# A change to a kernel

A Trainium2 kernel in raw Bass. Each change is traced through the code before it is run; then its result is given, and at the end why.

## The inputs

From the reference program:

~~~python
kernel_name = 'mk_gnn_resnorm_d4_gnn_r16_839b92'
~~~

The reference program's inputs, by name, type and shape:

~~~text
x: float32 [6250, 256]
src: int32 [106250]
dst: int32 [106250]
edge_weight: float32 [106250]
L0_gnn_w_self: float32 [256, 256]
L0_gnn_w_neigh: float32 [256, 256]
L1_gnn_W1: float32 [3, 256, 256]
L1_gnn_b1: float32 [3, 256]
L1_gnn_W2: float32 [3, 256, 256]
L1_gnn_b2: float32 [3, 256]
L1_gnn_eps: float32 [3]
L1_gnn_gamma: float32 [3, 256]
L1_gnn_beta: float32 [3, 256]
L2_gnn_W_gc: float32 [256, 256]
L2_gnn_b_gc: float32 [256]
L2_gnn_W_res: float32 [256, 256]
L2_gnn_b_res: float32 [256]
L2_gnn_Wg: float32 [256, 64]
L2_gnn_bg: float32 [64]
L2_gnn_w1: float32 [64, 256, 512]
L2_gnn_b1: float32 [64, 512]
L2_gnn_w2: float32 [64, 512, 256]
L2_gnn_b2: float32 [64, 256]
L2_gnn_gamma: float32 [256]
L2_gnn_beta: float32 [256]
L3_gnn_weight: float32 [256, 256]
L3_gnn_learnable_diag: float32 [256]
L3_gnn_bias: float32 [256]
~~~

## The kernel

This version passes the check below. Parts that the changes do not touch are left out, as marked.

~~~python
import itertools
import concourse.bass as bass
from concourse import mybir
from contextlib import ExitStack
N = 6250
E = 106250
D = 256
P = 128
NT = -(-N // P)
LAST = N - (NT - 1) * P
NPAD = NT * P
QT = 4
# ... lines 13 to 19 left out
NCH = (-(-((E + (P - 1) * NT) // P) // HALF) | 1) * HALF
# ... lines 21 to 24 left out
PASSES = 6
# ... lines 26 to 37 left out
def general(nc, ctx, a, out, PS):
# ... lines 39 to 44 left out
    def sem(name):
        s = ctx.enter_context(nc.semaphore(f"general_{name}"))
        numbers.append(s.num)
        return s
# ... lines 49 to 55 left out
    X = sb("X", NT * D)
    Hb = sb("Hb", NT * D)
    ACC = sb("ACC", NT * D)
    ring = sb("ring", 4 * QW)
    pick = sb("pick", 2 * QW)
    REC = sb("REC", NCH * 4)
# ... lines 62 to 92 left out
    def bank(b, w=512, off=0):
        return PS[:, b * 512 + off:b * 512 + off + w]
    Z = ring[:, 0:2 * QW]
# ... lines 96 to 167 left out
    s_ys = [sem(f"expert_outputs{j}_stored") for j in range(MB)]
# ... lines 169 to 212 left out
    class Steps:
        def __init__(self, e, s):
            self.e, self.s, self.at, self.n, self.alone = e, s, 0, 0, False
        def link(self, ins):
            ins.then_inc(self.s, 1)
            self.at = self.at + 1
            self.n += 1
            wait(self.e, self.s, self.at) if self.alone else self.e.wait_ge(self.s, self.at)
            self.alone = False
# ... lines 222 to 225 left out
        def sync(self):
            self.e.wait_ge(self.s, self.at)
# ... lines 228 to 235 left out
        last = NT - (NQ - 1) * QT
# ... lines 237 to 254 left out
    def at(buf, c, w=1):
# ... lines 256 to 361 left out
    def expert_scalar(act, S, normalise):
# ... lines 363 to 389 left out
        for q, nt, _ in groups(act):
            normalise("bn", q, nt, part(X, q, nt)).then_inc(s_fin, 1)
    def expert_vector(dve, V, statistics):
# ... lines 393 to 407 left out
        v.tensor_tensor(RT[:, 0:NT], second, best, ALU.subtract).then_inc(s_gap, 1)
# ... lines 409 to 472 left out
        for q, nt, _ in groups(dve):
            acc = tiles(part(ACC, q, nt), nt)
            v.tensor_tensor(acc, acc, vec(3, nt), ALU.subtract).then_inc(s_cen, 1)
# ... lines 476 to 490 left out
    def general_sp(sp):
# ... lines 492 to 527 left out
        sp.dma_start(X[0:LAST, (NT - 1) * D:NT * D], a["x"][(NT - 1) * P:N, :]).then_inc(s_x, 16)
# ... lines 529 to 581 left out
        for j in range(2):
            sp.wait_ge(s_win[j], 16 * ROUND * sum(LOTS) // 2)
# ... lines 584 to 593 left out
    def general_pool(pool):
# ... lines 595 to 623 left out
        def lot_round(k, i):
            r = i * 2 + sum(LOTS[:k])
            for b in range(2):
                if not (fixed(r) and r == 0):
                    wait(pool, s_win[b], (i + sum(LOTS[:k]) // 2) * (16 * ROUND))
                src = pend[:, (r + b) * W:(r + b + 1) * W] if fixed(r) else pend[:, DS((r + b) * W, W)]
                pool.dma_start(LOT[:, b * W:(b + 1) * W], src).then_inc(s_lot[b], 16)
            for b in range(2):
                wait(pool, s_lot[b], (i + sum(LOTS[:k]) // 2) * 16 + 16)
# ... lines 633 to 817 left out
    def general_act(act):
        S = Steps(act, s_act)
# ... lines 820 to 895 left out
        def late(k, q, nt):
            if k in (0, 5):
                normalise(k, q, nt, part(X, q, nt)).then_inc(s_fin, 1)
# ... lines 899 to 931 left out
    def general_dve(dve):
        V = Steps(dve, s_dve)
# ... lines 934 to 936 left out
        v.memset(X[:, (NT - 1) * D:NT * D], 0.0).then_inc(s_clean, 1)
# ... lines 938 to 1002 left out
        A = Steps(dve, s_sorta)
# ... lines 1004 to 1081 left out
        def consume(k, q, nt):
            dve.wait_ge(s_mm, q + NQ * k + 1)
            if k == 4:
# ... lines 1085 to 1087 left out
                v.tensor_copy(at(Hb, q * (QT * NE), nt * NE), bank(6, nt * NE)).then_inc(s_lgc, 1)
# ... lines 1089 to 1174 left out
GT = WT // GC
# ... lines 1176 to 1183 left out
DENSE_PASSES = (1, 2, 3, 4)
# ... lines 1185 to 1188 left out
HELD_IN = {1: DENSE, 2: sorted(DENSE + LATE), 3: sorted(DENSE + LATE), 4: sorted(DENSE + LATE4)}
STORED_AT = {t: i for i, t in enumerate(DENSE + LATE)}
NS = len(STORED_AT)
DBASE = [sum(len(HELD_IN[j]) for j in DENSE_PASSES if j < k) for k in range(PASSES)]
SPARSE = [[t for t in range(NT) if t not in (HELD_IN[k] if k in DENSE_PASSES else WEIGHTED[k])] for k in range(PASSES)]
GROUPS = [GT * len(SPARSE[k]) for k in range(PASSES)]
GBASE = [sum(GROUPS[:k]) for k in range(PASSES + 1)]
DSTEPS = {k: GT * (len(SPARSE[k]) - 2) for k in DENSE_PASSES}
# ... lines 1197 to 1205 left out
BINNED = [(0, t) for t in DENSE] + [(1 if j < SORTED1 else 3, t) for j, t in enumerate(SORT_LATER)]
BIN_AT = [APART * i for i in range(ND)] + [3 + SORT_APART[1] * i for i in range(SORTED1)] + [3 + SORT_APART[3] * i for i in range(NT - ND - SORTED1)]
BUILT = [(0, t) for t in DENSE] + [(1, t) for t in LATE] + [(5, t) for t in WEIGHTED[5]]
# ... lines 1209 to 1223 left out
HEAD_AT = [x for x, n in enumerate(HEAD_PACE) for _ in range(n)]
assert len(HEAD_AT) == HEAD
AW = max(b - a for a, b in zip(QB, QB[1:])) * P // 4
XB = sorted({b for a, e in zip(QB, QB[1:]) for b in (a, (a + e + 1) // 2)} | {NT})
XN = len(XB) - 1
XA = 3
XW = max(b - a for a, b in zip(XB, XB[1:])) * P
RP = 2 * D
HST = RP + 2
PL = NT * HST
HNB = 3
LASTP = 2
PLANE_AT = [0, D]
RBG = -(-NT // 3)
# ... lines 1238 to 1244 left out
OFFSETS = [dict(Z=1, T=2, L=3, A=4, F=5, Q=6, F2=7, N=8, R=9, S=10)] + \
    [dict(O=-1, Z=1, T=2, H=3, L=4, F=5, Q=6, F2=7, R=8, S=9)] * 2 + \
    [dict(O=-1, Z=1, T=2, H=3, L=4, X=4, F=5, Q=6, F2=7, Q2=8, F3=9, N=9, R=10, S=11)] + \
    [dict(O=-1, Z=1, T=2, L=4, F=5, GT=6, G=8, LG=9), dict(Z=1, T=2, L=3, F=4, Q=5, F2=6, N=7)]
STEPS = [GROUPS[k] + max(9, *OFFSETS[k].values()) for k in range(PASSES)]
def dense_step(k, b):
    return (b - HEAD) * DSTEPS[k] // (len(HELD_IN[k]) * NT - HEAD) if b >= HEAD else -1
def widened_at(k, e):
    i, x = divmod(e, XN)
# ... lines 1254 to 1257 left out
def freed_at(k, q):
    i, n = divmod(q, QN)
    return widened_at(k, i * XN + max(x for x in range(XN) if XB[x] < QB[n + 1]))
def _sequence(k):
    due = [(GT * j + GT - 1, 1, q, "sparse", j) for j, q in enumerate(SPARSE[k])]
    if k in DENSE_PASSES:
        due += [(dense_step(k, (i + 1) * NT - 1), 0, q, "dense", i) for i, q in enumerate(HELD_IN[k])]
        ends, step = [], 0
        while due:
            ready = [d for d in due if d[0] <= step]
            if ready and (not ends or step >= ends[-1][0] + 2):
                first = min(ready, key=lambda d: (d[0] + 2 * d[1], d[1]))
                assert step <= first[0] + 2 - (first[1] == 0)
                due.remove(first)
                ends.append((step, *first[2:]))
# ... lines 1273 to 1275 left out
    for i, q in enumerate(WEIGHTED[k]):
        last = BUILD_AT[BUILT.index((k, q))] + LASTB[k]
        ends.append((last + (2 - last) % GT, q, "weighted", i))
    assert len({e for e, *_ in ends}) == NT
    return sorted(ends)
SEQ = [_sequence(k) for k in range(PASSES)]
PLACE = [{tile: p for p, (_, tile, _, _) in enumerate(seq)} for seq in SEQ]
EVENTS = [{} for _ in range(PASSES)]
for _k in range(PASSES):
    for _p, (_e, _t, _, _) in enumerate(SEQ[_k]):
        for _name, _o in OFFSETS[_k].items():
            EVENTS[_k].setdefault(_e + _o, []).append((_name, _p))
IN_ORDER = [next((t for t in range(NT) if PLACE[4][t] > p), NT) for p in range(NT)]
RANKED = [0]
while RANKED[-1] < NT:
    _p = len(RANKED) - 1
    RANKED.append(min(RANKED[-1] + 3, IN_ORDER[min(_p, NT) - 1] if _p else 0))
ROUNDS = len(RANKED) - 1
# ... lines 1294 to 1304 stand in the diff
FIN_5 = FIN_BN + NQ
LN_BN = 5 * NT
LN_5 = LN_BN + NQ
FIRST_ROWS = 30
HCH = 18
NHG = NCH // HCH
assert NHG * HCH == NCH
ONES_AT = {4 + 2 * h: h for h in range(NHG)}
COUNT_AT = {g + 2: h for g, h in ONES_AT.items()}
assert max(COUNT_AT) < GROUPS[2]
WIDEN = {}
REFILL = {}
for _k in DENSE_PASSES:
    for _e in range(len(HELD_IN[_k]) * XN):
        WIDEN.setdefault(widened_at(_k, _e), []).append((_k, _e))
    for _q in range(QA, len(HELD_IN[_k]) * QN):
        REFILL.setdefault(freed_at(_k, _q - QA), []).append((_k, _q))
def gnn(nc, a, out):
# ... lines 1323 to 1327 left out
    with ctx:
# ... lines 1329 to 1337 left out
        def sem(name):
            return fast.enter_context(nc.semaphore(name))
# ... lines 1340 to 1346 left out
        planes = [dram(f"planes{k}", (NPAD, RP)) if k in DENSE_PASSES else None for k in range(PASSES)]
# ... lines 1348 to 1352 left out
        HH = sb("HH", 3 * NT * D)
        ACC, Hb, X = (HH[:, n * NT * D:(n + 1) * NT * D] for n in range(3))
        ring = sb("ring", 4 * QW)
        pick = sb("pick", 2 * QW + 64)
        more = sb("more", RING * GC * (HST + P) - 4 * QW - 2 * QW - 64)
        def rounded(name, at, cols):
            return nc.alloc_sbuf_tensor_at(name, [P, cols], f32r, offset=base + 4 * at)
        WIDE_AT = -(-PL // 8) * 8
        BB = -(-(WIDE_AT + XA * XW) // 8) * 8
        PLANES = rounded("plane_rows", 0, PL)
        WIDE = rounded("wide_blocks", WIDE_AT, XA * XW)
        SLOTR = rounded("slot_rows", 3 * NT * D, RING * GC * HST)
        PICKR = rounded("slot_picks", 3 * NT * D + RING * GC * HST, RING * GC * P)
        REC = sb("REC", NCH * 4)
# ... lines 1367 to 1369 left out
        assert nc.sbuf_base == wv_at + 4 * WBUF * D
        TZ = sb("TZ", D)
# ... lines 1372 to 1374 left out
        HN = sb("HN", HNB * RP)
# ... lines 1376 to 1408 left out
        NEED = TZ[:, P:P + MCR].bitcast(i32)
        assert MC + 2 * MCR + NE <= 2 * D
        nchb, trii, onesl, real = TM1[:, 0:P], TM1[:, P:2 * P], TZ[:, 0:P], tri[:, LAST:LAST + 1]
# ... lines 1412 to 1446 left out
        s_fe = [sem(f"features{j}_stored") for j in range(2)]
        s_xf = sem("features_loaded")
        s_as = [sem(f"dense_tile{j}_stored") for j in range(2)]
        s_al = [sem(f"dense_part{j}_loaded") for j in range(QA)]
        s_ax = sem("dense_parts_widened")
# ... lines 1452 to 1457 stand in the diff
        s_hs = [sem(f"own_rows{j}_loaded") for j in range(2)]
        s_acc = [sem(f"second_outputs{j}_loaded") for j in range(len(ACC_PARTS) - 1)]
        s_pick = sem("pick_groups_built")
# ... lines 1461 to 1502 left out
        s_ys = [sem(f"expert_outputs{j}_stored") for j in range(MB)]
# ... lines 1504 to 1515 left out
        def bank(b, w=512, off=0):
            return PS[:, b * 512 + off:b * 512 + off + w]
        R = REC[:, 0:NCH * 3].bitcast(i32).rearrange("p (t f j) -> p t f j", t=NT, f=3)
# ... lines 1519 to 1522 left out
        def plane(n, t, w=D):
            return PLANES[:, t * HST + PLANE_AT[n]:t * HST + PLANE_AT[n] + w]
        PLANES3 = PLANES.rearrange("p (t d) -> p t d", t=NT)
        SLOT3 = SLOTR.rearrange("p (j d) -> p j d", d=HST)
        AB_AT = 3 * NT * D - QA * AW
        AB = [HH[:, AB_AT + j * AW:AB_AT + (j + 1) * AW].bitcast(u8) for j in range(QA)]
        FE = [HH[:, AB_AT - (j + 1) * D:AB_AT - j * D] for j in range(2)]
        XR = [HH[:, AB_AT - (j + 3) * D:AB_AT - (j + 2) * D] for j in range(3)]
        def new_row_at(m, w=D):
            return HN[:, m % HNB * RP:m % HNB * RP + w]
        def new_low_at(m):
            return HN[:, m % HNB * RP + D:(m % HNB + 1) * RP]
        OHW = HCH * P // 2 + HCH * NT // 2
        def ecols(n, dt=f32):
            v = HH[:, HB + n * EW:HB + (n + 1) * EW]
            return v.bitcast(dt) if dt != f32 else v
        HB = BB + 2 * NT * BC + 8 * WT + 3 * WT + OHW + NT + WT * BC * 5 // 2 + 2 * WT * WT + 8 * BC
        assert WT * (NT + WT) <= WT * BC * 5 // 2 + WT * WT
        SRCI, OHI = ecols(0, i32), ecols(2, i32)
        SHI, SLO = ecols(1), ecols(0)
        assert HB + 3 * EW <= AB_AT
        spot, limit = [0], [PL]
        def scratch(cols, dt=f32):
            v = HH[:, spot[0]:spot[0] + cols]
            spot[0] += cols
            assert spot[0] <= limit[0]
# ... lines 1549 to 1558 left out
        assert spot[0] <= NT * D
# ... lines 1560 to 1562 left out
        X0 = HH[:, spot[0]:spot[0] + NT * D]
        X0_AT = spot[0]
        assert X0_AT + NT * D <= PL
# ... lines 1566 to 1574 left out
        BS = [scratch(WT), scratch(WT), bank(7, WT, 256)] + [scratch(WT) for _ in range(6)]
# ... lines 1576 to 1593 left out
        ENDS = HH[:, S0 + NCH * 4:S0 + NCH * 4 + 8].bitcast(i32)
        ENDH = HH[:, S0 + NCH * 4 + 8:S0 + NCH * 4 + 16]
        GE = HH[:, S0 + NCH * 4 + 16:S0 + NCH * 4 + 16 + ENDB * NT].rearrange("p (b t) -> p b t", b=ENDB)
        PADW = 173
        PADT = [HH[:, S0 + NCH * 4 + 512 + n * PADW:S0 + NCH * 4 + 512 + (n + 1) * PADW].bitcast(i32) for n in range(2)]
        GROW = HH[:, S0 + NCH * 4 + 1024:S0 + NCH * 4 + 1024 + P].bitcast(i32)
        GLT = HH[:, S0 + NCH * 4 + 1024 + P:S0 + NCH * 4 + 1024 + 2 * P]
        RIDX = HH[:, S0 + NCH * 4 + 1536:S0 + NCH * 4 + 1537].bitcast(u32)
        LIM = HH[:, S0 + NCH * 4 + 1537:S0 + NCH * 4 + 1538]
        SLOT = ring[:, 0:SLOTS * RS].rearrange("p (j d) -> p j d", d=RS)
        def slot_row(k, slot, lo, w):
            if k in DENSE_PASSES:
                return SLOTR[:, slot * HST + lo:slot * HST + lo + w]
# ... lines 1607 to 1639 left out
        B5L = HH[:, 0:2 * NT * BC]
# ... lines 1641 to 1654 left out
        assert spot[0] <= NCH
        OWN5 = HH[:, BB + 2 * NT * BC + NCH:BB + 2 * NT * BC + NCH + NT * BC]
# ... lines 1657 to 1664 left out
        class Steps:
            def __init__(self, e, s):
                self.e, self.s, self.at, self.n, self.alone = e, s, 0, 0, False
            def link(self, ins):
                ins.then_inc(self.s, 1)
                self.at = self.at + 1
                self.n += 1
                wait(self.e, self.s, self.at) if self.alone else self.e.wait_ge(self.s, self.at)
                self.alone = False
            def loop(self, start, end, per):
                base, n = self.at, self.n
                with self.e.Fori(start, end) as i:
                    self.at = (i - start) * per + base if per else base
                    yield i
                assert self.n - n == per, (self.n - n, per)
                self.at = base + (end - start) * per
# ... lines 1681 to 1687 left out
        def at(buf, c, w=1):
# ... lines 1689 to 1695 left out
        def part(buf, q, nt):
            return at(buf, q * QW, nt * D)
        def tile(buf, q):
            return buf[:, q * D:(q + 1) * D]
# ... lines 1700 to 1708 left out
        def w_count(k):
            return 16 * sum(W_DMAS[:k + 1])
# ... lines 1711 to 1716 left out
        def sparse_before(k):
            return sum(len(SPARSE[j]) for j in range(k))
# ... lines 1719 to 1722 left out
            return j, GATHERED[j][1]
        def operands_before(k, t):
            return nth(k, PLACE[k][t]) + 1
# ... lines 1726 to 1732 stand in the diff
            return m % NT >= NT - LASTP
        def wait_planes(e, m, at=range(HNB)):
            for j in at:
                late = sum(by_pool(n) for n in range(j, m, HNB))
                early = len(range(j, m, HNB)) - late
                if early:
                    e.wait_ge(s_pl[j], 16 * early)
                if late:
                    e.wait_ge(s_pp[j], 16 * late)
        def nth(k, q):
            return k * NT + q
        def hid(k, q):
            return (k - 1) * NT + q
        def fin_count(k, q):
            return (FIN_5 if k == 5 else k * NT) + q
# ... lines 1748 to 1751 left out
        def small(at, k, p):
            return SM[:, at + nth(k, p) % 2:at + nth(k, p) % 2 + 1]
# ... lines 1754 to 1757 left out
        def lanes_at(g):
            free = range(DSTEPS[4], STEPS[4])
            made = 0
            for step in free:
                known = 2 * max([RANKED[p + 1] for p in range(NT) if SEQ[4][p][0] + OFFSETS[4]["LG"] < step] + [0])
# ... lines 1763 to 1767 left out
        def total(k, p, w=D):
            _, q, kind, i = SEQ[k][p]
            if kind == "dense":
                n = DBASE[k] + i
                return bank(5 + n % 2, w), s_dq, XN * (n + 1)
# ... lines 1773 to 1776 left out
        def tile_at(k, p):
            return SEQ[k][p][1]
        def events(k, g):
            return sorted(EVENTS[k].get(g, []), key=lambda e: (e[1], OFFSETS[k][e[0]]))
# ... lines 1781 to 1784 left out
        def build_step(k, g):
            return [(u, g - BUILD_AT[u]) for u, (of, _) in enumerate(BUILT) if of == k and 0 <= g - BUILD_AT[u] <= LASTB[k]]
        def weighted(u):
            return SUMMED.index(BUILT[u]) if BUILT[u] in SUMMED else None
        def pair_at(u, pos):
            own = BUILT[u][1] // 4
            return ([m for m in range(NB - 1) if m != own] + [NB - 1, own])[pos]
# ... lines 1792 to 1809 left out
        def x_tile(k, t):
            return tile(X0 if k == 0 else X, t)
        def hidden_bank(k, b):
            return bank(2, P, D + b * P) if k == 1 else bank(3, P, b * P)
        def layer_bank(k):
            return 4 if k in DENSE_PASSES else 2
        def bins_of(m):
            return [b for b in range(4 * m, 4 * m + 4) if b < NT]
        def weighted_pairs(f):
            return sum(weighted(n // NB) is not None for n in range(max(f, 0)))
        def bin_step(k, g):
            return [(b, SHORT.get(g - BIN_AT[b], -1) if k == 0 else g - BIN_AT[b])
                    for b, (of, _) in enumerate(BINNED) if of == k and 0 <= g - BIN_AT[b] <= 11]
# ... lines 1823 to 1829 stand in the diff
            found = []
            for n in sorted(numbers):
                if found and found[-1][1] == n:
                    found[-1][1] = n + 1
                else:
                    found.append([n, n + 1])
            return [range(lo, hi) for lo, hi in found]
# ... lines 1837 to 1842 left out
        def _(sp):
            sp.wait_ge(s_clean, 1)
            for f, name in enumerate(("dst", "src", "edge_weight")):
# ... lines 1846 to 1855 left out
            def weights(k):
# ... lines 1857 to 1864 left out
                elif k <= 3:
# ... lines 1866 to 1873 left out
                elif k == 4:
# ... lines 1875 to 1887 left out
            for d0 in range(0, NT, 7):
                starts = load_values(sp, STI, d0, 7, FLEN - CAPT)
                for d in range(d0, d0 + 7):
                    if d >= 4:
                        sp.wait_ge(s_r[d % 4], 16 * (d // 4))
                    sp.dma_start(R[:, d], frows[:, DS(starts[d - d0], CAPT)].rearrange("f (p j) -> p f j", p=P)).then_inc(s_r[d % 4], 16)
# ... lines 1894 to 1907 left out
            def store_row(k, p):
                q = tile_at(k, p)
                rows = slice(q * P, (q + 1) * P)
                m = new_row(k, p)
                if k == 4:
                    sp.wait_ge(s_u, nth(4, p) + 1)
                    sp.dma_start(x2_dram[rows, :], new_row_at(m)).then_inc(s_hn[m % HNB], 16)
# ... lines 1915 to 1918 left out
            def store_features(p):
                q = tile_at(3, p)
                sp.wait_ge(s_fin, fin_count(3, p) + 1)
                sp.dma_start(feats_dram[q * P:(q + 1) * P, :], FE[p % 2]).then_inc(s_fe[p % 2], 16)
            def load_first(p):
                q = tile_at(3, p)
                if p >= 3:
                    sp.wait_ge(s_var, ln_count(3, p - 3, 1))
                sp.dma_start(XR[p % 3], planes[1][q * P:(q + 1) * P, 0:D]).then_inc(s_xr[p % 3], 16)
            def store_planes(k, p):
                q = tile_at(k, p)
                m = new_row(k, p)
                if by_pool(m):
                    return
                sp.wait_ge(s_low, m + 1)
                sp.dma_start(planes[k + 1][q * P:(q + 1) * P, :], new_row_at(m, RP)).then_inc(s_pl[m % HNB], 16)
            def load_own(k, p):
                q = tile_at(k, p)
# ... lines 1937 to 1939 left out
            def widened_of(q):
                return sum(b < QB[q + 1] for b in XB[:-1])
            def load_quarter(k, a):
                i, q = divmod(a, QN)
                n = DBASE[k] * QN + a
                if n >= QA:
                    sp.wait_ge(s_ax, XN * ((n - QA) // QN) + widened_of((n - QA) % QN))
# ... lines 1947 to 1952 left out
            def load_rows(k, r):
                n = rebuilt(k, r)
# ... lines 1955 to 1959 left out
                if r == 0 and k > 1:
                    sp.wait_ge(s_dq, XN * DBASE[k])
                if k == 1:
                    over = [q for q in range(NT) if X0_AT + q * D < (3 * r + 3) * HST and X0_AT + (q + 1) * D > 3 * r * HST]
                    if over:
# ... lines 1965 to 1976 stand in the diff
                if k == 2:
                    sp.wait_ge(s_clean, 4)
                    sp.dma_start(SRCI[0:EP, 0:EC], a["src"].rearrange("(p c) -> p c", c=EC)).then_inc(s_in, 16)
                if k == 3:
                    sp.wait_ge(s_hist, NHG)
                for g in range(STEPS[k]):
                    if k < 4 and g == (GROUPS[0] - 8 if k == 0 else DSTEPS[k]):
# ... lines 1984 to 1998 left out
                    for name, p in events(k, g):
                        if name == "O" and k == 4:
                            load_own(k, p)
                        if name == "X":
# ... lines 2003 to 2007 left out
                        if name == "S":
                            store_planes(k, p)
                    if k < 4 and g + 2 in REBUILD[k + 1]:
                        load_rows(k + 1, REBUILD[k + 1][g + 2])
                    if k == 4 and g == 2:
# ... lines 2013 to 2018 stand in the diff
            def load_bins(to, t, j):
                sp.dma_start(to.rearrange("p (f c) -> p f c", f=2),
                             b5_dram.rearrange("p (f s c) -> p f s c", f=2, s=NT)[:, :, t, :]).then_inc(s_raw[j], 16)
# ... lines 2022 to 2024 left out
            for e in range(NE):
# ... lines 2026 to 2043 left out
                if e in (10, 20, 30, 40):
                    lo, hi = NT * (e - 10) // 40, NT * e // 40
                    sp.wait_ge(s_route, 4)
                    sp.dma_start(tiles(X[:, lo * D:hi * D], hi - lo),
# ... lines 2048 to 2050 left out
            for j in range(HNB):
                sp.wait_ge(s_hn[j], rows_stored(j, 5 * NT))
            sp.wait_ge(s_cmp, len(SPARSE[5]))
            for j, (lo, hi) in enumerate(zip(ACC_PARTS, ACC_PARTS[1:])):
# ... lines 2055 to 2061 left out
            for q, nt in groups():
                sp.wait_ge(s_fin, q + FIN_BN + 1)
                rows = tables[5][q * QT * P:(q * QT + nt) * P, :]
                sp.dma_start(rows.rearrange("(t p) d -> p t d", p=P), tiles(part(X, q, nt), nt)).then_inc(s_tab, 16)
# ... lines 2066 to 2087 left out
        def _(pool):
# ... lines 2089 to 2104 left out
            def gather(k, g):
# ... lines 2106 to 2111 left out
                for j in range(GC):
                    c = g % GT * GC + j
                    at_rows = IDX5[:, t * WT + c:t * WT + c + 1] if k == 5 else R[:, t, 1, c:c + 1].bitcast(u32)
                    slot = n % RING * GC + j
                    dense = k in DENSE_PASSES
                    to = slot_row(k, slot, 0, RP).bitcast(f32) if dense else slot_row(k, slot, 0, D)
                    pool.indirect_dma_start(to, None, planes[k] if dense else tables[k],
                                            bass.IndirectOffsetOnAxis(ap=at_rows, axis=0)).then_inc(s_slot[slot], 16)
            for k in range(5):
                if k:
                    for p in range(NT - LASTP, NT):
                        m = new_row(k - 1, p)
                        q = tile_at(k - 1, p)
                        pool.wait_ge(s_low, m + 1)
                        pool.dma_start(planes[k][q * P:(q + 1) * P, :], new_row_at(m, RP)).then_inc(s_pp[m % HNB], 16)
# ... lines 2127 to 2129 left out
            for j in range(HNB):
# ... lines 2131 to 2158 left out
        def _(pe):
# ... lines 2160 to 2173 left out
            def products(k, g):
# ... lines 2175 to 2179 left out
                for i in range(GC):
# ... lines 2181 to 2183 left out
                    if k in DENSE_PASSES and k > 1:
                        last = mm(bank(j % 2, RP), slot_pick(k, slot), slot_row(k, slot, 0, RP), start=c == 0, stop=c == WT - 1)
                    elif k == 1:
# ... lines 2187 to 2193 left out
            def dense(k, found):
                for b in found:
                    i, t = divmod(b, NT)
                    n = DBASE[k] + i
                    x = next(x for x in range(XN) if XB[x] <= t < XB[x + 1])
                    e = XN * n + x
                    if t == 0 and n >= 2:
# ... lines 2201 to 2211 stand in the diff
                    if k > 1:
                        last = mm(bank(5 + n % 2, RP), WIDE[:, at_block:at_block + P], plane(0, t, RP), start=t == 0, stop=t == NT - 1)
                    for m in range(2 if k == 1 else 0):
                        w = D + 2 if k == 1 and m == 1 else D
                        last = mm(bank(5 + n % 2, w), WIDE[:, at_block:at_block + P], plane(m, t, w), start=t == 0 and m == 0,
                                  stop=t == NT - 1 and m == 1, skip_group_check=True)
                    if t == XB[x + 1] - 1:
                        last.then_inc(s_dq, 1)
# ... lines 2220 to 2229 left out
            def blocks_of(u, pos, b, sources, targets, slot):
                m, t = pair_at(u, pos), BUILT[u][1]
                spare = (slot - 1) % len(sources)
                for j in range(1 if m == NB - 1 else 2):
                    w = P if m == NB - 1 else 2 * P
                    own = 2 * m + j == t // 2
                    last = mm(bank(b, w, j * 2 * P), sources[slot][:, j * P:(j + 1) * P], targets[slot][:, j * 2 * P:j * 2 * P + w],
                              start=True, stop=not own, skip_group_check=True)
                    for c, half in ((0, 1), (1, 0), (1, 1)) if own else ():
# ... lines 2239 to 2471 left out
            for q, nt in groups():
                if q >= 2:
                    pe.wait_ge(s_var, ln_count("bn", q - 2))
                for h in range(0, nt, 2):
                    w = min(2, nt - h) * D
                    b = 4 + q % 2 * 2 + h // 2
                    mm(bank(b, w), ident[:, :], X[:, q * QW + h * D:q * QW + h * D + w], start=True, stop=False, skip_group_check=True)
# ... lines 2479 to 2492 left out
        def _(act):
            S = Steps(act, s_act)
# ... lines 2495 to 2499 left out
            def norms(p):
# ... lines 2501 to 2504 left out
                S.link(fn(SQ, bank(layer_bank(0), D), ACT.Square, accum_out=small(16, 0, p)))
# ... lines 2506 to 2510 left out
            def operand(p):
# ... lines 2512 to 2516 left out
                fn(TZ[:, :], sums, ACT.Copy).then_inc(s_z, 1)
            def copy_transposes(k, q):
# ... lines 2519 to 2522 left out
                elif n:
# ... lines 2524 to 2532 left out
                last.then_inc(s_m1, 1)
            def normalise(k, p):
                q = tile_at(k, p)
                m = new_row(k, p)
                dst = {0: new_row_at(m), 3: FE[p % 2], 5: tile(Hb, q)}[k]
                if k == 0:
                    wait_planes(act, m, [m % HNB])
                if k == 3 and p >= 2:
                    act.wait_ge(s_fe[p % 2], 16 * (p // 2))
                act.wait_ge(s_rs, ln_count(k, p, k == 3))
                last = fn(dst, unit(k, p), ACT.Identity, bias=small(12, k, p), scale=small(8, k, p))
                if k == 3:
                    S.link(last)
                    wait_planes(act, m, [m % HNB])
                    last = fn(new_row_at(m), FE[p % 2], ACT.Copy, scale=ROUT[:, q:q + 1])
                last.then_inc(s_fin, 1)
            def gate_copy(p):
                act.wait_ge(s_gate, p + 1)
                if p:
                    act.wait_ge(s_lg, p)
# ... lines 2553 to 2586 left out
            def source_one_hots(u, pos):
# ... lines 2588 to 2604 left out
                S.link(last)
# ... lines 2606 to 2625 left out
            def widen(k, e):
                i, x = divmod(e, XN)
                q = next(q for q in range(QN) if QB[q] <= XB[x] < QB[q + 1])
                n = DBASE[k] * QN + i * QN + q
                e += DBASE[k] * XN
                if XB[x] == QB[q]:
                    act.wait_ge(s_al[n % QA], 16 * (n // QA + 1))
                if e >= XA:
                    act.wait_ge(s_dq, e - XA + 1)
# ... lines 2635 to 2685 left out
            def first_weights(c):
                wait(act, s_here_w, needs[c])
                fn(W1S[c % 2], HH[:, DS(slots[c] + W_AT, 2 * HID)], ACT.Copy).then_inc(s_w1, 1)
# ... lines 2689 to 2741 left out
        def _(dve):
# ... lines 2743 to 2784 left out
            def sort_into_bins(b, n):
                of, t = BINNED[b]
                dl, own, s1, rank, over, base, most, valid, rest_ = BS
# ... lines 2788 to 2790 left out
                if n == 0:
# ... lines 2792 to 2819 left out
                    v.tensor_reduce(BCNT, OHS1.rearrange("p k s -> p s k"), AX.X, ALU.add).then_inc(s_bd, 1)
# ... lines 2821 to 2844 left out
                if n == 10:
                    dve.wait_ge(s_bp, 2 * b + 2)
                    bins = BINS[b % 2]
                    if b >= 2:
                        dve.wait_ge(s_bin, b - 1)
                        dve.wait_ge(s_oxs, NB * sum(early in BIN_OF for early in range(b - 1)))
# ... lines 2851 to 2902 left out
            def compact(i, n):
# ... lines 2904 to 2906 left out
                if n == 0:
# ... lines 2908 to 2916 left out
                    v.tensor_tensor(PREST, weight, FLD[:, 3, :], ALU.subtract)
# ... lines 2918 to 2921 left out
                    v.tensor_tensor(FLD[:, 5, :], PREST, FLD[:, 4, :], ALU.subtract)
# ... lines 2923 to 2934 left out
                if n == 2:
                    if i == 0:
                        for j in range(HNB):
# ... lines 2938 to 2946 left out
                    V.link(v.tensor_tensor(W5[:, c], W5[:, c], moved(5), ALU.add))
                    v.tensor_scalar(SL5[:, c], moved(2), -1.0, None, ALU.add)
                    V.link(v.tensor_copy(PREST[:, 0:WT], moved(1)))
                    v.scalar_tensor_tensor(IDX5[:, c], PREST[:, 0:WT], float(P), moved(0), ALU.mult, ALU.add).then_inc(s_cmp, 1)
            def low_part(k, p):
                m = new_row(k, p)
                dve.wait_ge(s_fin, fin_count(k, p) + 1)
# ... lines 2954 to 2959 stand in the diff
                c = slice(g * HCH, (g + 1) * HCH)
                v.tensor_copy(SLOP, SLO[:, c])
                V.link(v.tensor_copy(SHIP, SHI[:, c]))
                v.tensor_tensor(OHL, LANES1.unsqueeze(1).broadcast_to((P, HCH, P)), SLOP.unsqueeze(2).broadcast_to((P, HCH, P)), ALU.is_equal)
                v.tensor_tensor(OHH, LANES1[:, 0:NT].unsqueeze(1).broadcast_to((P, HCH, NT)),
                                SHIP.unsqueeze(2).broadcast_to((P, HCH, NT)), ALU.is_equal).then_inc(s_oh, 1)
            def background(k, g):
# ... lines 2967 to 2995 left out
                if k == 4:
                    if g == DSTEPS[4]:
                        dve.wait_ge(s_dq, XN * (DBASE[4] + len(HELD_IN[4])))
                    lane_one_hots(lanes_at(g))
                    if g == 2:
# ... lines 3001 to 3006 left out
                        V.link(v.tensor_reduce(HELD5, OWN5.rearrange("p (s c) -> p s c", s=NT), AX.X, ALU.add))
                        v.tensor_reduce(col[:, 11:12], HELD5, AX.X, ALU.add).then_inc(s_bad, 1)
                    if g == 4:
# ... lines 3010 to 3013 left out
                        V.link(v.tensor_reduce(col[0:1, 5:6], HELD5[0:1, :], AX.X, ALU.add))
# ... lines 3015 to 3026 left out
            def operand(k, p):
                n = nth(k, p)
                q = tile_at(k, p)
                sums, s, value = total(k, p)
# ... lines 3031 to 3041 stand in the diff
                        last = v.tensor_tensor(TZ[:, :], TZ[:, :], total(k, p, RP)[0][:, D:RP], ALU.add)
                elif k == 4:
                    V.link(v.tensor_scalar(TZ[:, :], sums, RIN[:, q:q + 1], None, ALU.mult))
                    last = v.scalar_tensor_tensor(TZ[:, :], total(k, p, RP)[0][:, D:RP], RIN[:, q:q + 1], TZ[:, :], ALU.mult, ALU.add)
                else:
                    V.link(v.tensor_tensor(TZ[:, :], sums, row(1), ALU.mult))
                    last = v.tensor_tensor(TZ[:, :], tile(X, q), TZ[:, :], ALU.subtract)
                last.then_inc(s_z, 1)
            def finish(k, p):
                n = nth(k, p)
                q = tile_at(k, p)
                m = new_row(k, p)
# ... lines 3054 to 3056 left out
                if k == 4:
                    if p < HNB:
                        wait_planes(dve, 4 * NT, [m % HNB])
                    else:
                        dve.wait_ge(s_hn[m % HNB], rows_stored(m % HNB, m))
                        dve.wait_ge(s_gate, p - HNB + 1)
                    v.tensor_tensor(new_row_at(m), bank(4, D), row(0), ALU.add).then_inc(s_u, 1)
# ... lines 3064 to 3066 left out
                u = unit(k, p)
                if k == 0:
                    dve.wait_ge(s_nrm, p + 1)
                    V.link(v.tensor_scalar(small(20, 0, p), small(20, 0, p), 1e-12, None, ALU.max))
# ... lines 3071 to 3077 stand in the diff
                    V.link(v.tensor_tensor(u, u, row(0), ALU.add))
                variance(k, p)
                if k in (1, 2, 3):
                    dve.wait_ge(s_var, ln_count(k, p))
                    V.link(v.scalar_tensor_tensor(u, u, mean_of(k, p), row(1), ALU.subtract, ALU.mult))
            def rescale(k, p):
                q = tile_at(k, p)
                m = new_row(k, p)
                u = unit(k, p)
                if k in (0, 5):
                    scales(k, p)
                    return
                dve.wait_ge(s_sd, ln_count(k, p))
                v.reciprocal(small(8, k, p), small(4, k, p)).then_inc(s_rs, 1)
                dve.wait_ge(s_rs, ln_count(k, p))
                V.link(v.scalar_tensor_tensor(u, u, small(8, k, p), row(2), ALU.mult, ALU.add))
                if k < 3:
                    wait_planes(dve, m, [m % HNB])
                    v.tensor_scalar(new_row_at(m), u, 0.0, None, ALU.max).then_inc(s_fin, 1)
                else:
                    dve.wait_ge(s_xr[p % 3], 16 * (p // 3 + 1))
                    V.link(v.scalar_tensor_tensor(u, u, 0.0, XR[p % 3], ALU.max, ALU.add))
                    variance(3, p)
            def positions(p):
# ... lines 3102 to 3104 left out
                V.link(v.tensor_reduce(RANK[:, c], RMUL[:, 0:n * NE].rearrange("p (n e) -> p n e", e=NE), AX.X, ALU.add))
# ... lines 3106 to 3108 left out
            def ranked(p):
                last = None
                for i, t in enumerate(range(RANKED[p], RANKED[p + 1])):
# ... lines 3112 to 3114 left out
            def best_of(value, chosen, s, q):
                V.link(v.tensor_reduce(value, LT, AX.X, ALU.max))
                V.link(v.scalar_tensor_tensor(TOP, LT, value, IM[:, :], ALU.is_equal, ALU.mult))
                V.link(v.tensor_reduce(chosen, TOP, AX.X, ALU.min))
                return v.tensor_scalar(one_hot_of(s, q), IM[:, :], chosen, None, ALU.is_equal)
            def route(p):
                q = tile_at(4, p)
# ... lines 3122 to 3142 left out
            def lane_one_hots(found):
                for n in found:
# ... lines 3145 to 3147 left out
            def one_pass(k):
                if k == 1:
                    dve.wait_ge(s_prod, group(1, 0))
                    wait_planes(dve, NT)
                    v.memset(PLANES3[:, FIRST_ROWS:NT, RP:HST].bitcast(f32), 1.0).then_inc(s_clean, 1)
                    v.memset(SLOT3[:, :, RP:HST].bitcast(f32), 1.0)
                    for g in range(2):
                        picks(1, g)
                for g in range(STEPS[k]):
# ... lines 3157 to 3159 left out
                    elif ahead < GROUPS[k] + 2 and 0 < k < 4:
# ... lines 3161 to 3169 left out
                    for name, p in events(k, g):
# ... lines 3171 to 3174 left out
                        if name == "F2":
# ... lines 3176 to 3178 left out
                        if name == "R":
# ... lines 3180 to 3183 left out
                    if k == 0 and g == GROUPS[0] - 10:
# ... lines 3185 to 3188 left out
                        v.memset(PLANES3[:, 0:FIRST_ROWS, RP:HST].bitcast(f32), 1.0).then_inc(s_clean, 1)
# ... lines 3190 to 3209 left out
            v.tensor_tensor(RT[:, 0:NT], SECOND, BEST, ALU.subtract).then_inc(s_gap, 1)
# ... lines 3211 to 3282 left out
            for n in range(2 * NT):
# ... lines 3284 to 3294 left out
                if s == 1:
# ... lines 3296 to 3298 left out
                    v.tensor_tensor(CEN[t % 4], tile(ACC, t), row(3), ALU.subtract).then_inc(s_cen, 1)
# ... lines 3300 to 3311 left out
            v.tensor_tensor(row(1), row(1), mean, ALU.subtract).then_inc(s_bns, 1)
# ... lines 3313 to 3372 left out
~~~

## The check

Each version is built for the chip and then run in the instruction-level simulator with its race detector on. The run must end, and the outputs must be finite and agree with the reference within bounds. A version can fail by a data race, a semaphore race, a deadlock, NaN or inf, wrong values, a read of memory that it has not written, or a refusal by the build. The simulator fills memory that was never written with NaN and refuses most reads of bytes that still belong to an earlier tile.

## Change 1, to the kernel above

~~~diff
--- before.py
+++ after.py
@@ -1294,11 +1294,19 @@
 OHN = 24
 PAIRS = 6
 ACC_PARTS = [0, 7, 16, NT]
+IN_PLACE = [{45, 46, 47, 48}] + [{SEQ[_k][p][1] for p in range(NT - 4, NT)} for _k in range(1, 4)] + [set(), set()]
+assert all(SEQ[_k][PLACE[_k][q]][0] + OFFSETS[_k]["R"] > DSTEPS[_k] for _k in range(1, 4) for q in IN_PLACE[_k])
+RELOADED = [{}]
+for _k in range(1, 5):
+    _rows = [[t for t in range(3 * r, min(3 * r + 3, NT)) if t not in IN_PLACE[_k - 1]] for r in range(RBG)]
+    RELOADED.append({r: found for r, found in enumerate(_rows) if found})
+    assert all(found == list(range(found[0], found[-1] + 1)) for found in RELOADED[_k].values())
+    assert list(RELOADED[_k]) == list(range(len(RELOADED[_k])))
 REBUILD = [{} for _ in range(PASSES + 1)]
 for _k in range(1, 5):
     _at = 0
-    for _r in range(RBG):
-        _stored = max(SEQ[_k - 1][PLACE[_k - 1][t]][0] for t in range(3 * _r, min(3 * _r + 3, NT))) + OFFSETS[_k - 1]["S"]
+    for _r, _found in RELOADED[_k].items():
+        _stored = max(SEQ[_k - 1][PLACE[_k - 1][t]][0] for t in _found) + OFFSETS[_k - 1]["S"]
         _at = max(_at + 1, _stored + 2, (GROUPS[0] - 6 if _k == 1 else DSTEPS[_k - 1] + 1) + _r)
         REBUILD[_k][_at] = _r
 FIN_BN = 4 * NT
@@ -1452,6 +1460,7 @@
         s_dq = sem("dense_parts_done")
         s_rl = [sem(f"plane_rows{j}_loaded") for j in range(3)]
         s_low = sem("low_parts_made")
+        s_here_row = sem("rows_written_in_place")
         s_hn = [sem(f"new_rows{j}_stored") for j in range(HNB)]
         s_pl = [sem(f"new_planes{j}_stored") for j in range(HNB)]
         s_pp = [pool_sem(f"last_planes{j}_stored") for j in range(HNB)]
@@ -1726,7 +1735,9 @@
         def new_row(k, p):
             return k * NT + p
         def rebuilt(k, r):
-            return (k - 1) * RBG + r
+            return sum(len(RELOADED[j]) for j in range(1, k)) + r
+        def placed(k, q):
+            return sum(len(IN_PLACE[j]) for j in range(k)) + sum(PLACE[k][t] <= PLACE[k][q] for t in IN_PLACE[k])
         def rows_stored(j, m):
             return 16 * sum(n // NT == 4 for n in range(j, m, HNB))
         def by_pool(m):
@@ -1823,7 +1834,7 @@
         def compaction(c):
             return [(i, c - PACK_AT[i]) for i in range(len(SPARSE[5])) if 0 <= c - PACK_AT[i] <= 5]
         def rows_needed(k, r):
-            return max(new_row(k - 1, PLACE[k - 1][t]) for t in range(3 * r, min(3 * r + 3, NT))) + 1
+            return max(new_row(k - 1, PLACE[k - 1][t]) for t in RELOADED[k][r]) + 1
         w1_rows = a["L2_gnn_w1"].rearrange("e d h -> (e d) h")
         w2_rows = a["L2_gnn_w2"].rearrange("e h d -> (e h) d")
         def clear_ranges():
@@ -1965,12 +1976,11 @@
                         sp.wait_ge(s_u, nth(0, max(PLACE[0][q] for q in over)) + 1)
                 if n >= 3:
                     sp.wait_ge(s_rl[n % 3], 16 * (n // 3))
-                t = min(3, NT - 3 * r)
-                sp.dma_start(PLANES3[:, 3 * r:3 * r + t, 0:RP].bitcast(f32),
-                             planes[k][3 * r * P:(3 * r + t) * P, :].rearrange("(t p) d -> p t d", p=P)).then_inc(s_rl[n % 3], 16)
+                t = len(RELOADED[k][r])
+                at = RELOADED[k][r][0]
+                sp.dma_start(PLANES3[:, at:at + t, 0:RP].bitcast(f32),
+                             planes[k][at * P:(at + t) * P, :].rearrange("(t p) d -> p t d", p=P)).then_inc(s_rl[n % 3], 16)
             for k in range(5):
-                if k in (1, 2, 3):
-                    wait_planes(sp, k * NT)
                 if k == 4:
                     for j in range(2):
                         sp.wait_ge(s_fe[j], 16 * len(range(j, NT, 2)))
@@ -2013,6 +2023,7 @@
                         sp.wait_ge(s_bin, NT)
                         sp.dma_start(b5_dram, B5ALL).then_inc(s_b5, 16)
                 if k < 4:
+                    wait_planes(sp, (k + 1) * NT)
                     weights(k + 1)
             sp.wait_ge(s_route, 3)
             sp.dma_start(B1R, a["L2_gnn_b1"]).then_inc(s_b1, 16)
@@ -2201,11 +2212,13 @@
                         pe.wait_ge(s_z, operands_before(*HELD[n - 2]))
                     if t == XB[x]:
                         pe.wait_ge(s_ax, e + 1)
-                    if i == 0 and t % 3 == 0:
+                    if i == 0 and t in IN_PLACE[k - 1]:
+                        pe.wait_ge(s_here_row, placed(k - 1, t))
+                    elif i == 0 and t == RELOADED[k][t // 3][0]:
                         r = rebuilt(k, t // 3)
                         if r == 0:
                             pe.wait_ge(s_clean, 2)
-                        if r == FIRST_ROWS // 3:
+                        if k == 1 and r == FIRST_ROWS // 3:
                             pe.wait_ge(s_clean, 3)
                         pe.wait_ge(s_rl[r % 3], 16 * (r // 3 + 1))
                     at_block = e % XA * XW + (t - XB[x]) * P
@@ -2954,6 +2967,13 @@
                 wait_planes(dve, m, [m % HNB])
                 V.link(v.tensor_scalar(new_low_at(m).bitcast(i32), new_row_at(m).bitcast(i32), -4096, None, ALU.bitwise_and))
                 v.tensor_tensor(new_low_at(m), new_row_at(m), new_low_at(m), ALU.subtract).then_inc(s_low, 1)
+                q = tile_at(k, p)
+                if q in IN_PLACE[k]:
+                    dve.wait_ge(s_low, m + 1)
+                    if k:
+                        dve.wait_ge(s_dq, XN * DBASE[k + 1])
+                    v.tensor_tensor(plane(0, q), new_row_at(m), new_low_at(m), ALU.subtract)
+                    v.tensor_copy(plane(1, q), new_low_at(m)).then_inc(s_here_row, 1)
             def one_hot(g):
                 if g:
                     dve.wait_ge(s_hist, g)
@@ -3031,11 +3051,17 @@
                 dve.wait_ge(s, value)
                 dve.wait_ge(s_t, n)
                 if k in (1, 2, 3):
-                    r = rebuilt(k, q // 3)
                     hs = plane(0, q).bitcast(f32)
-                    dve.wait_ge(s_rl[r % 3], 16 * (r // 3 + 1))
+                    if q in IN_PLACE[k - 1]:
+                        dve.wait_ge(s_here_row, placed(k - 1, q))
+                    else:
+                        r = rebuilt(k, q // 3)
+                        dve.wait_ge(s_rl[r % 3], 16 * (r // 3 + 1))
                     if k == 1:
                         v.tensor_copy(RIN[:, q:q + 1], total(k, p, D + 1)[0][:, D:D + 1])
+                    if q in IN_PLACE[k - 1]:
+                        V.link(v.tensor_tensor(TZ[:, :], hs, plane(1, q).bitcast(f32), ALU.add))
+                        hs = TZ[:, :]
                     last = v.scalar_tensor_tensor(TZ[:, :], hs, EPS1[:, 0:1], sums, ALU.mult, ALU.add)
                     if k > 1:
                         V.link(last)
@@ -3071,7 +3097,11 @@
                     V.link(v.reciprocal(small(20, 0, p), small(20, 0, p)))
                     last = v.scalar_tensor_tensor(u, bank(layer_bank(0), D), small(20, 0, p), tile(X0, q), ALU.mult, ALU.add)
                 else:
-                    last = v.tensor_tensor(u, bank(layer_bank(k), D), plane(0, q).bitcast(f32) if k in (1, 2, 3) else tile(X, q), ALU.add)
+                    own = plane(0, q).bitcast(f32) if k in (1, 2, 3) else tile(X, q)
+                    if k in (1, 2, 3) and q in IN_PLACE[k - 1]:
+                        V.link(v.tensor_tensor(u, own, plane(1, q).bitcast(f32), ALU.add))
+                        own = u
+                    last = v.tensor_tensor(u, bank(layer_bank(k), D), own, ALU.add)
                 last.then_inc(s_u, 1)
                 dve.wait_ge(s_u, n + 1)
                 if k:
~~~

### Trace

1. Hunks in order.
 - Tables: `IN_PLACE`, `RELOADED`, and `REBUILD` taken from the reloaded groups only.
 - New semaphore `s_here_row`.
 - `rebuilt` renumbers the loads; `placed` counts in-place rows.
 - `rows_needed` ranges over the reloaded rows.
 - `load_rows` loads `t` rows from `at`. `wait_planes(sp, k * NT)` moves from the start of passes 1 to 3 to the end of passes 0 to 3, before `weights(k + 1)`.
 - `dense` on PE waits on `s_here_row` or on `s_rl`.
 - `low_part` on DVE writes `plane(0, q)` and `plane(1, q)`.
 - `operand` and `finish` rebuild the own row as plane 0 plus plane 1.

2. Constants. NT = 49, HST = 514, RP = 512, PL = 25186, RBG = 17. `NHG * HCH == NCH` with HCH = 18 is consistent with NCH = 882 and WT = 18. The weighted ends are rounded to 2 modulo GT, the sparse ends are GT*j + GT - 1, and an assert requires all ends of a pass to be distinct.

3. RELOADED for pass 1. Rows 0 to 44 remain, so r = 0..14 hold three rows each. Groups 15 (45, 46, 47) and 16 (48) vanish. The keys are 0..14, so the asserts hold there. For passes 2 to 4 the last four tiles of `SEQ[k]` depend on the held tile lists, which are left out. A scattered set could trip the contiguity assert, but the printed lines do not show one.

4. Load numbering. `rebuilt(1, r)` = 0..14 and `rebuilt(2, 0)` = 15. Load 15 uses `s_rl[0]`, first waits for 16 * 5 = 80, and raises it to 96. PE and DVE wait for 16 * (15 // 3 + 1) = 96. All three call the same function, so the counts agree. For k = 1 the `s_clean` wait for 3 falls at t = 30, because r = 10 still exists. The tiles 45 to 48 come later on PE, so their ones columns are covered too.

5. PE branch. A tile not in place always has its group in `RELOADED[k]`, so the index `RELOADED[k][t // 3][0]` exists. The first reloaded row of a group waits for the whole group's DMA. An in-place t waits for `placed(k - 1, t)`. For pass 1, tile 45 needs 1 if it comes first in `PLACE[0]`, and tile 48 then needs 4. `low_part` runs in place order, so the k-th increment belongs to the k-th row. Only i == 0 waits, and PE program order covers later i.

6. Can PE's increment-based wait pass before plane 0 is written? `v.tensor_tensor(plane(0, q), ...)` carries no increment; the following copy does. VectorE's queue is strict FIFO in the Trainium skill's PSUM page, and a following DVE op starts after the pipe drains, so the copy's completion stands behind both writes. Its input `new_low_at(m)` is complete through `dve.wait_ge(s_low, m + 1)`.

7. Who may overwrite `new_row_at(m)` while DVE still reads it for the planes? The store starts on `s_low`, so `wait_planes` in ACT's `normalise` alone does not order row m + 3 after these reads. ACT also waits for `s_rs` of place p + 3, raised by DVE in `rescale` or, in pass 3, its later scaling. In pass 0 the low part fits R = 9, and F2 of p + 3 comes no earlier than e + 6 + 7, with ends at least two apart. In pass 3 R = 10 stands against e + 6 + 9. DVE issues the reads first, so the `s_rs` chain closes it. In passes 1 and 2 DVE itself writes the row, behind the wait of its own `V.link` in `rescale`.

8. Old readers of plane q, k > 0. PE's dense matmuls of pass k are all counted by `XN * DBASE[k + 1]`, since DBASE[k + 1] includes pass k. DVE's own reads in `operand` and `finish` precede `low_part` for the same q and are waited for through `s_u`. Where a DMA loaded q, it was awaited in `operand`; for a q in `IN_PLACE[k - 1]`, `operand` waited on `s_here_row`. No SP load of the next pass covers q, because RELOADED leaves it out.

9. Pass 0 has no `s_dq` wait; the bytes there belong to X0. Plane 45 covers columns 23130..23641 and plane 48 ends at 25183. X0_AT is at most 25186 - 12544 = 12642. With X0_AT near 12544, plane 45 covers X0 tiles 41 to 43, plane 46 covers 43 to 45, plane 47 covers 45 to 47, and plane 48 covers 47 and 48. In ascending place order each is consumed by DVE's own `finish` by then. The exact X0_AT and any weighted tiles of pass 0 are left out. A much smaller X0_AT would hit an unread X0 tile. The choice of exactly 45 to 48 fits the safe layout, but the printed lines do not prove it.

10. Does DVE's `s_dq` wait close a cycle? The new assert puts R of every in-place row after DSTEPS[k], while `dense_step` stays below DSTEPS[k]. PE's dense work needs operands of HELD[n - 2], whose Z events are earlier DVE steps. Head blocks for the next pass use rows 0 to 27, which are still stored and reloaded. No cycle appears.

11. Moved SP wait. At the end of pass k SP has issued its stores, and Pool issues the last two at the start of its pass k + 1 after `s_low`. Pass k's tail does not need `weights(k + 1)` on the printed lines. For k = 0 to 2 only the order against `weights` changes; k = 3 gains a wait that Pool's pass 4 prologue meets. `planes` are still stored for every row, so gathers and `load_first` find their data.

12. Numbers. `low` is row minus row with 12 bits cleared, so row minus low is the high part exactly and the sum restores the row. In `operand`, TZ is written after `s_t` and the add is linked before TZ is read. In `finish`, u is linked before the bank add. Each instruction has at most one PSUM tensor input: the new adds read SBUF only, from partition 0.

13. Space and operands. No new tensor, and one more semaphore. Planes were already written by DVE memsets; f32r output of values with at most 12 significant bits keeps them if that format holds that many. The Trainium skill does not say the width.

14. Weighing. The riskiest new access is the in-place write over pass 0's X0 tail, ordered by the wait on `s_u` in `finish` before `low_part`. Next is the DVE read of `new_row_at` against ACT, closed by `act.wait_ge(s_rs, ...)`. The remaining doubts rest on omitted tables: X0_AT, pass 0 order and the contiguity assert. No printed line leads to a failure, so a pass is forecast.

Verdict before the run: it passes the check (chance of passing: 72 in 100).

### Result

The version passed the check. It also gave the right result on a Trainium2 chip.

## Why change 1 passed

A near version read memory that it had not written, or went out of bounds:

~~~text
RuntimeError: Attempt to read data for sbuf tensor plane_rows_49 (id: 10) accessed memory that's potentially conflicting with
  - HH (line 1345, 
~~~

From that version to this one (the hunks that bear on the fault; 11 others are left out):

~~~diff
--- before.py
+++ after.py
@@ -1537,15 +1538,7 @@
         FE = [HH[:, AB_AT - (j + 1) * D:AB_AT - j * D] for j in range(2)]
         XR = [HH[:, AB_AT - (j + 3) * D:AB_AT - (j + 2) * D] for j in range(3)]
-        def in_place(m):
-            k, p = divmod(m, NT)
-            return SEQ[k][p][1] in IN_PLACE[k]
         def new_row_at(m, w=D):
-            if in_place(m):
-                at = SEQ[m // NT][m % NT][1] * HST
-                return HH[:, at:at + w]
             return HN[:, m % HNB * RP:m % HNB * RP + w]
         def new_low_at(m):
-            if in_place(m):
-                return new_row_at(m, RP)[:, D:RP]
             return HN[:, m % HNB * RP + D:(m % HNB + 1) * RP]
         OHW = HCH * P // 2 + HCH * NT // 2
@@ -2977,7 +2965,14 @@
                 m = new_row(k, p)
                 dve.wait_ge(s_fin, fin_count(k, p) + 1)
-                wait_new_row(dve, m)
+                wait_planes(dve, m, [m % HNB])
                 V.link(v.tensor_scalar(new_low_at(m).bitcast(i32), new_row_at(m).bitcast(i32), -4096, None, ALU.bitwise_and))
                 v.tensor_tensor(new_low_at(m), new_row_at(m), new_low_at(m), ALU.subtract).then_inc(s_low, 1)
+                q = tile_at(k, p)
+                if q in IN_PLACE[k]:
+                    dve.wait_ge(s_low, m + 1)
+                    if k:
+                        dve.wait_ge(s_dq, XN * DBASE[k + 1])
+                    v.tensor_tensor(plane(0, q), new_row_at(m), new_low_at(m), ALU.subtract)
+                    v.tensor_copy(plane(1, q), new_low_at(m)).then_inc(s_here_row, 1)
             def one_hot(g):
                 if g:
@@ -3065,4 +3060,7 @@
                     if k == 1:
                         v.tensor_copy(RIN[:, q:q + 1], total(k, p, D + 1)[0][:, D:D + 1])
+                    if q in IN_PLACE[k - 1]:
+                        V.link(v.tensor_tensor(TZ[:, :], hs, plane(1, q).bitcast(f32), ALU.add))
+                        hs = TZ[:, :]
                     last = v.scalar_tensor_tensor(TZ[:, :], hs, EPS1[:, 0:1], sums, ALU.mult, ALU.add)
                     if k > 1:
@@ -3100,5 +3098,9 @@
                     last = v.scalar_tensor_tensor(u, bank(layer_bank(0), D), small(20, 0, p), tile(X0, q), ALU.mult, ALU.add)
                 else:
-                    last = v.tensor_tensor(u, bank(layer_bank(k), D), plane(0, q).bitcast(f32) if k in (1, 2, 3) else tile(X, q), ALU.add)
+                    own = plane(0, q).bitcast(f32) if k in (1, 2, 3) else tile(X, q)
+                    if k in (1, 2, 3) and q in IN_PLACE[k - 1]:
+                        V.link(v.tensor_tensor(u, own, plane(1, q).bitcast(f32), ALU.add))
+                        own = u
+                    last = v.tensor_tensor(u, bank(layer_bank(k), D), own, ALU.add)
                 last.then_inc(s_u, 1)
                 dve.wait_ge(s_u, n + 1)
~~~

The place most easily broken is the name under which an in-place row is written. `PLANES` is a second tensor, `plane_rows`, over bytes that `HH` also covers, and the reads of these rows use `plane(...)`, which slices `PLANES`.

In the near version `new_row_at` returned `HH[:, at:at + w]` for an in-place row, and `new_low_at` a slice of that. The new row and its low part were therefore written as `HH` and read as `plane_rows`. The message names just that pair: a read of `plane_rows_49` met bytes "potentially conflicting with" `HH`. It does not name the instruction; likely it is a PE matmul on `plane(m, t, w)` (pass 1) or `plane(0, t, RP)` (later passes), or DVE's read of `plane(0, q)`. The rule comes from the check's text and the message: most reads of bytes that still belong to another tensor are refused.

Here every new row goes to `HN`, a tensor of its own, and `low_part` writes `v.tensor_tensor(plane(0, q), ...)` and `v.tensor_copy(plane(1, q), ...)`, so writer and reader share a name. Plane 0 now holds the row minus its low part, so `operand` and `finish` add `plane(1, q).bitcast(f32)` to restore the row. The refusal concerns names over the same physical bytes; the near version on a chip: not run.

The trace in hindsight. The trace did not reach the near version's risk: no step asks under which tensor name the row is written. Steps 5, 6 and 12 come nearest, with the branch on PE, the signal and the exact sum.

Step 6 is false in "a following DVE op starts after the pipe drains": the Trainium skill's VectorE page says a next op that is not held starts earlier, and these operands all start at partition 0. The FIFO queue and the increment on the copy remain.

Recounted and right: 23130 and 25183 for the planes, 80 and 96 for load 15.

Step 3 (contiguity assert) and step 9 (`X0_AT`) rested on left-out lines; the pass settles the assert, and for the simulator the X0 overlap. Step 13's doubt on f32r width is met by the right values.

To carry over. When a change replaces a DMA reload by an engine write into bytes that two tensors cover, check that the write uses the same tensor name as the later reads, besides checking the order.
